# A change to a kernel

A Trainium2 kernel in raw Bass. Each change is traced through the code before it is run; then its result is given, and at the end why.

## The inputs

From the reference program:

~~~python
kernel_name = 'mk_conv_preact_d2_conv_nchw32_a29c12'
~~~

The reference program's inputs, by name, type and shape:

~~~text
x: float32 [16, 32, 256, 256]
L0_conv_w_c1: float32 [8, 32]
L0_conv_w_c2: float32 [128, 8]
L0_conv_weight1: float32 [4, 32, 32, 3, 3]
L0_conv_weight2: float32 [4, 32, 32, 3, 3]
L0_conv_weight3: float32 [4, 32, 32, 3, 3]
L1_conv_weight: float32 [32, 32, 64, 64]
L1_conv_bias: float32 [32, 1, 1]
~~~

## The kernel

This version passes the check below. Parts that the changes do not touch are left out, as marked.

~~~python
import numpy as np
import concourse.bass as bass
from concourse import mybir
from contextlib import ExitStack
P = 128
C = 32
IMG = 256
W2 = IMG + 2
E = 4
TAPS = 9
Q = 4
CHUNK = 2
# ... lines 13 to 20 left out
def constants():
# ... lines 22 to 30 left out
    masks[:, 1] = (q == 0) / WSCALE
    masks[:, 2] = (q >= 2) / (WSCALE * HALF)
    masks[:, 3] = (q <= 1) / (WSCALE * HALF)
# ... lines 34 to 40 stand in the diff
    with ExitStack() as ctx:
        sb = lambda n, s, d=f32: ctx.enter_context(nc.sbuf_tensor(n, s, d))
        ps = lambda n, s, d=f32: ctx.enter_context(nc.psum_tensor(n, s, d))
        sem = lambda n: ctx.enter_context(nc.semaphore(n))
        cst = sb("cst", [P, NCONST])
        same_group, to_group, to_channel, ident = (cst[:, i * P:(i + 1) * P] for i in range(4))
        mask = lambda i: cst[:, 5 * P + i:5 * P + i + 1]
        zero = mask(4)
        x_in = {k: sb(f"x_in_{k}", [P, 6, IMG]) for k in "CAB"}
        st_in = {k: sb(f"st_in_{k}", [P, 4, 512]) for k in "AB"}
        res = {k: sb(f"res_{k}", [P, n, IMG]) for k, n in (("C", 2), ("A", 6), ("B", 6), ("D", 4))}
        out = {k: sb(f"out_{k}", [P, n, IMG]) for k, n in (("C", 2), ("A", 6), ("B", 6), ("D", 4))}
        ring = [{k: sb(f"ring{n}_{k}", [P, 2, SLOTS * CHUNK, W2], f16) for k in "AB"} for n in range(3)]
        xn = sb("xn", [P, CHUNK, IMG])
        ex = [sb(f"ex{n}", [P, E, 6, C]) for n in range(3)]
        mixed = sb("mixed", [P, E, 6, C])
# ... lines 57 to 63 stand in the diff
        alpha = sb("alpha", [P, 3])
        final_scale = sb("final_scale", [P, 1])
        wc1_in = sb("wc1_in", [8, C])
        wc1t = sb("wc1t", [P, 8])
        wc1r = sb("wc1r", [8, P])
        wc2_in = sb("wc2_in", [P, 8])
        wc2t = sb("wc2t", [8, P])
        ones = sb("ones", [P, P])
# ... lines 72 to 78 stand in the diff
        stq = sb("stq", [P, 3])
        norm_next = sb("norm_next", [P, 2])
        norm_now = sb("norm_now", [P, 2])
# ... lines 82 to 86 left out
        mx = sb("mx", [P, C])
        lg = sb("lg", [P, C, E])
        ex_l = sb("ex_l", [P, C, E])
# ... lines 90 to 99 stand in the diff
        first_in = [sem(f"first{i}_in") for i in range(4)]
        loaded, sq_done, mx_done, sc_done, tr_done, ex_done, zeroed, dch, pch, ach, tiny, res_zeroed, rings_zeroed, passed = (
            sem(n) for n in ("loaded", "sq_done", "mx_done", "sc_done", "tr_done", "ex_done", "zeroed",
                             "dch", "pch", "ach", "tiny", "res_zeroed", "rings_zeroed", "passed"))
        x_here = {k: sem(f"x_here_{k}") for k in "CAB"}
        st_here = {k: sem(f"st_here_{k}") for k in "AB"}
        res_here = {k: sem(f"res_here_{k}") for k in "CABD"}
        stored = {k: sem(f"stored_{k}") for k in "CABD"}
        hi_ready = [sem(f"hi{n}_ready") for n in range(3)]
        lo_ready = [sem(f"lo{n}_ready") for n in range(3)]
        b_ready = [sem(f"b{n}_ready") for n in range(3)]
        conv_done = [sem(f"conv{n}_done") for n in range(3)]
        x1_ready, x1_stat, stat_read, bn1_aggr = (sem(n) for n in ("x1_ready", "x1_stat", "stat_read", "bn1_aggr"))
        w_mixed = [sem(f"w{n}_mixed") for n in range(3)]
# ... lines 114 to 122 stand in the diff
        @block.sync
        def _(sp):
            sp.dma_start(cst[:], consts).then_inc(loaded, 16)
            for n in range(3):
                sp.dma_start(stage[:, n, :], experts_d[n].rearrange("e o c h w -> (e o) (c h w)")).then_inc(loaded, 16)
# ... lines 128 to 134 stand in the diff
            xs = lambda s, q: xq[s, q]
            x1q = x1d.rearrange("s (b e) c a w -> s e a c b w", e=2)
            x1s = lambda s, q: x1q[s, q // 2, q % 2]
            xflat = x.rearrange("s c (r h) w -> s (c r) (h w)", r=4)
            def load_x(buf, s, b0, n):
                for q in range(Q):
                    sp.dma_start(x_in[buf][q * C:(q + 1) * C, 0:n, :], xs(s, q)[:, bass.ds(b0, n), :]).then_inc(x_here[buf], 16)
# ... lines 142 to 167 left out
            for half in range(2):
                with sp.Fori(half * S // 2, (half + 1) * S // 2) as s:
                    nxt = sp.snap((s + 1) % S)
                    n0 = sp.snap(s * NCH)
                    sp.wait_ge(turned, s * 8 + 1)
# ... lines 173 to 176 left out
                    with sp.Fori(0, 3) as i:
                        ni = sp.snap(n0 + i * 6)
                        for k, buf in ((0, "A"), (1, "B")):
# ... lines 180 to 182 left out
                            sp.wait_ge(lo_ready[0], ni + (3 * g + 3) + 1)
# ... lines 184 to 187 left out
                    for g, buf in ((7, "A"), (8, "B")):
                        sp.wait_ge(x1_ready, n0 + (3 * g + 1) + 1)
                        store_out(buf, s, 6 * g - 4)
                        sp.wait_ge(lo_ready[0], n0 + (3 * g + 3) + 1)
# ... lines 192 to 201 left out
                    nxt2 = sp.snap((s + 2) % S)
                    sp.wait_ge(stat_read, s * 8 + 8)
                    sp.sem_inc(passed, 1)
# ... lines 205 to 210 left out
                    sp.wait_ge(turned, s * 8 + 9)
                    r0 = sp.snap(s * ROWS - half * (M // 2)) if half else s * ROWS
                    for i, at in ((0, half), (1, 1 - half)):
                        for j in range(ROWS):
                            sp.dma_start(turned_d[bass.ds(r0 + j, 1), i, at].rearrange("a i x -> (a i) x"),
                                         w_cols[i][j * C:(j + 1) * C].rearrange("p x o -> p (x o)")).then_inc(turned_out, 16)
                    sp.wait_ge(x1_ready, n0 + NCH + 1)
# ... lines 218 to 225 stand in the diff
                    sp.wait_ge(x_here[k], 64 * (n * S + 1))
# ... lines 227 to 233 stand in the diff
        def copy_b(engine, n, slot):
            a, b = ring[n]["A"], ring[n]["B"]
            s0 = slot * CHUNK
# ... lines 237 to 249 left out
        def _(pe):
# ... lines 251 to 260 left out
            nc.tensor.matmul(prep_ps[:, 0:8], wc1r[:], cst[0:8, 3 * P:3 * P + 8], start=True, stop=True)
            nc.tensor.matmul(prep_ps2[0:8, 0:P], wc2_in[:], ident, start=True, stop=True).then_inc(tr_done, 1)
            pe.wait_ge(tiny, 2)
            def group_mean(k):
                pe.wait_ge(mean_ready, k + 1)
                nc.tensor.matmul(prep_ps[:, 0:1], same_group, mv[:, 0:1], start=True, stop=True).then_inc(gm_ready, 1)
# ... lines 267 to 273 left out
            def logits(k):
                pe.wait_ge(hid_ready, k + 1)
                nc.tensor.matmul(prep_ps2[:, 0:P], hbs[:], wc2t[:], start=True, stop=True).then_inc(log_ps, 1)
            def conv(n, t, slot, count, first):
                pe.wait_ge(b_ready[n], count + (1 + CREDIT))
                emptied = x1_ready if n == 2 else lo_ready[n + 1]
                pe.wait_ge(emptied, (count if first else count - 1) + 1)
# ... lines 281 to 321 left out
        def _(act):
# ... lines 323 to 330 left out
            def softmax_exp(k):
                act.wait_ge(lg_ready, k + 1)
                nc.scalar.activation(ex_l[:], lg[:], ACT.Exp, scale=1.0 / TEMP).then_inc(exp_ready, 1)
            def b_ring(n, slot, count):
                act.wait_ge(lo_ready[n], count + 1 + 1)
                act.wait_ge(conv_done[n], count - 2 + CREDIT)
                copy_b(nc.scalar.copy, n, slot).then_inc(b_ready[n], 1)
            def hi(n, t, edges, count):
# ... lines 339 to 349 left out
                last.then_inc(hi_ready[n], 1)
# ... lines 351 to 362 left out
            with act.Fori(0, S) as s:
                n0 = act.snap(s * NCH)
                step(n0, 2)
                with act.Fori(0, 4) as i:
                    ni = act.snap(n0 + i * 6)
# ... lines 368 to 374 left out
        def _(dve):
            n_ch = [0]
            def link(ins):
                n_ch[0] += 1
                ins.then_inc(dch, 1)
                dve.wait_ge(dch, n_ch[0])
# ... lines 381 to 387 stand in the diff
            nc.vector.memset(minus_half[:], -0.5)
            link(nc.vector.memset(ones[:], 1.0))
            ones_done = n_ch[0]
            for n in range(3):
                for counter in (conv_done[n], b_ready[n]):
                    dve.sem_inc(counter, CREDIT)
                dve.sem_inc(lo_ready[n], 1)
                dve.sem_inc(w_ready[n], 1)
            for counter in (x1_ready, x1_stat, *stored.values()):
                dve.sem_inc(counter, 1)
            nc.vector.memset(dev[:, 0:1], 0.0).then_inc(zeroed, 1)
            dve.wait_ge(ach, 1)
            link(nc.vector.tensor_scalar(alpha[:], norms[:], 1e-15, None, ALU.max))
            link(nc.vector.tensor_tensor(final_scale[:], alpha[:, 0:1], alpha[:, 1:2], ALU.mult))
            link(nc.vector.scalar_tensor_tensor(final_scale[:], final_scale[:], HALF / WSCALE, alpha[:, 2:3], ALU.mult, ALU.mult))
            link(nc.vector.reciprocal(alpha[:], alpha[:]))
            link(nc.vector.tensor_scalar(alpha[:], alpha[:], WSCALE, None, ALU.mult))
# ... lines 405 to 411 stand in the diff
                    first_stats(k - 2)
                dve.wait_ge(tr_done, k + 1)
# ... lines 414 to 421 left out
            link(nc.vector.tensor_copy(wc1t[:], prep_ps[:, 0:8]))
# ... lines 423 to 426 left out
            link(ins)
            dve.sem_inc(turned_out, 1)
            dve.sem_inc(turned, 1)
            def turn_rising(i):
                cols = bass.ds(i * 16, 16)
                nc.vector.tensor_copy(w_cols[0][:, cols, :], w_rows[:, :, cols].rearrange("p o x -> p x o")).then_inc(turned, 1)
            def turn_falling(i):
                src = w_rows[:, :, M - 16 * i:M - 16 * (i + 1):-1]
                nc.vector.tensor_copy(w_cols[1][:, 16 * i:16 * (i + 1), :], src.rearrange("p o x -> p x o")).then_inc(turned, 1)
            dk = [0]
            def chain(ins, n_before):
                dk[0] += 1
                ins.then_inc(dch, 1)
                dve.wait_ge(dch, n_before + dk[0])
            def take_mean(k, nb):
                dve.sem_inc(passed, 1)
                nc.vector.bn_aggr(mv[:], bn0[:].rearrange("p a b -> p (a b)")).then_inc(mean_ready, 1)
# ... lines 444 to 454 left out
            def take_hidden(k, nb):
                dve.wait_ge(hid_ps, k + 1)
                nc.vector.tensor_scalar(hbs[:], prep_ps[0:8, 0:P], 0.0, None, ALU.max).then_inc(hid_ready, 1)
            def take_logits(k, nb):
                dve.wait_ge(log_ps, k + 1)
                lp = prep_ps2[:, 0:P].rearrange("p (o e) -> p o e", e=E)
                chain(nc.vector.tensor_reduce(mx[:], lp, AX.X, ALU.max), nb)
                nc.vector.tensor_tensor(lg[:], lp, mx[:].unsqueeze(2).to_broadcast([P, C, E]), ALU.subtract
                                        ).then_inc(lg_ready, 1)
            def take_coeff(k, nb):
                dve.wait_ge(exp_ready, k + 1)
                chain(nc.vector.tensor_reduce(den[:], ex_l[:], AX.X, ALU.add), nb)
                chain(nc.vector.reciprocal(rden[:], den[:]), nb)
                nc.vector.tensor_tensor(coeff[:].rearrange("p e o -> p o e"), ex_l[:],
                                        rden[:].unsqueeze(2).to_broadcast([P, C, E]), ALU.mult).then_inc(coeff_ready, 1)
# ... lines 470 to 473 left out
            def lo(n, t, edges, count):
                dve.wait_ge(hi_ready[n], count + 1)
# ... lines 476 to 478 left out
                for b, k, sc in spans(n, edges, base):
                    at = lambda kind: ring[n]["A"][:, kind, slot * CHUNK + b:slot * CHUNK + b + k, 1:1 + IMG]
# ... lines 481 to 485 left out
                last.then_inc(lo_ready[n], 1)
            def x1(t, buf, at_block, uses, bn_slot, count):
# ... lines 488 to 530 left out
            with dve.Fori(0, S) as s:
# ... lines 532 to 570 left out
                dve.sem_inc(passed, 1)
                chain(nc.vector.bn_aggr(mv1_now[:], bn1[:].rearrange("p a b -> p (a b)")), nb)
                nc.vector.tensor_copy(mv1[:, bass.ds(s, 1), :].rearrange("p a b -> p (a b)"), mv1_now[:]).then_inc(bn1_aggr, 1)
                dve.wait_ge(bn1_aggr, k1)
                assert dk[0] == per_sample
        @block.gpsimd
        def _(pool):
# ... lines 578 to 586 left out
            def norms_of(k, pb):
                pool.wait_ge(stq_ready, k + 1)
                pool.sem_inc(passed, 1)
# ... lines 590 to 595 left out
                pool.sem_inc(passed, 1)
            pk = [0]
            def link(ins, before):
                pk[0] += 1
                ins.then_inc(pch, 1)
                pool.wait_ge(pch, before + pk[0])
                pool.sem_inc(passed, 1)
            def weights(n, k, pb):
# ... lines 604 to 610 left out
                pool.sem_inc(passed, 1)
            def normalise(t, buf, at_block, here, count, pb):
                if here is not None:
                    pool.wait_ge(x_here[buf], here)
                pool.wait_ge(lo_ready[0], count + 1)
                pool.wait_ge(conv_done[0], count - 2 + CREDIT)
                pool.wait_ge(b_ready[0], count - 1 + CREDIT)
                pool.sem_inc(passed, 1)
                s0 = (t % SLOTS) * CHUNK
                hi, lo = (ring[0]["A"][:, k, s0:s0 + CHUNK, 1:1 + IMG] for k in range(2))
                if t == NCH - 1:
                    nc.gpsimd.memset(ring[0]["A"][:, 0, s0:s0 + CHUNK, :].rearrange("p a b -> p (a b)").bitcast(f32), 0.0).then_inc(hi_ready[0], 1)
                    nc.gpsimd.memset(ring[0]["A"][:, 1, s0:s0 + CHUNK, :].rearrange("p a b -> p (a b)").bitcast(f32), 0.0).then_inc(lo_ready[0], 1)
                    return
                src = x_in[buf][:, at_block:at_block + CHUNK, :]
                nc.gpsimd.tensor_scalar(hi, src, norm_now[:, 0:1], norm_now[:, 1:2], ALU.mult, ALU.add).then_inc(hi_ready[0], 1)
                link(nc.gpsimd.tensor_scalar(xn[:], src, norm_now[:, 0:1], norm_now[:, 1:2], ALU.mult, ALU.add), pb)
                pool.wait_ge(hi_ready[0], count + 1)
                nc.gpsimd.tensor_tensor(lo, xn[:], hi, ALU.subtract).then_inc(lo_ready[0], 1)
            def start(k, count, here, pb):
                pool.wait_ge(lo_ready[0], count + 1)
                pool.sem_inc(passed, 1)
                link(nc.gpsimd.tensor_scalar(norm_now[:], norm_next[:], 1.0, None, ALU.mult), pb)
                for n in range(3):
                    normalise(n, "C", 2 * n, here if n == 0 else None, count + n, pb)
                    pool.wait_ge(coeff_ready, k)
                    pool.wait_ge(w_ready[n], k)
                    pool.sem_inc(passed, 1)
# ... lines 639 to 665 left out
M = 64
KY = 16
def spectral_constants():
# ... lines 669 to 671 left out
    c, s = c65[:, :M], s65[:, :M]
# ... lines 673 to 676 left out
    by_pair = np.concatenate([np.arange(0, IMG, 2), np.arange(1, IMG, 2)])
    i = np.arange(M // 2)
    ky = np.stack([i, np.where(i, M - i, M // 2)], 1).reshape(-1)
    back_h = np.concatenate([c.T[ky], s.T[ky]], 0)[:, by_pair]
    back_w = np.concatenate([(c + s).T, (c - s).T], 0) / (IMG * IMG)
# ... lines 682 to 685 left out
MW2 = 2 * (M + 1)
NH = M + 1
WAVE = 256.0
XSCALE = 64.0
OFF_W, OFF_BACK = 2 * NH, 2 * NH + 4 * MW2
OFF_GROUP = OFF_BACK + 2 * IMG
OFF_PICK = OFF_GROUP + P
NSPEC = OFF_PICK + C
ROWS = 4
ROWS = 4
def load_weights(engine, turned_d, k, t, wt, here):
    rows = turned_d[ROWS * k + t]
    if k or t:
        engine.dma_start(wt[:, t, :], rows.rearrange("a h i x -> (a h i) x")).then_inc(here, 16)
        return
    engine.dma_start(wt[0:2 * C, t, :], rows[0].rearrange("h i x -> (h i) x")).then_inc(here, 16)
# ... lines 702 to 708 stand in the diff
    with ExitStack() as ctx:
# ... lines 710 to 721 stand in the diff
        root = sb("root", [P, S])
        var = sb("var", [P, S])
        expo = sb("expo", [P, S])
        ones = sb("ones", [P, P])
        spread = sb("spread", [P, 2, S, C])
        norm = sb("norm", [P, 2, S, C])
        scale_now = [sb(f"scale_now{i}", [P, C]) for i in range(2)]
# ... lines 729 to 735 stand in the diff
        y_mid = sb("y_mid", [P, 2, C])
        fs = [sb(f"fs{i}", [P, 2, 2, 4, NS, M]) for i in range(2)]
        f_mid = sb("f_mid", [C, P])
# ... lines 739 to 749 stand in the diff
        block = ctx.enter_context(nc.Block())
        xv = x1d.rearrange("s p c a w -> s p c (a w)")
# ... lines 752 to 763 stand in the diff
            def store(half, q, last_n):
                sp.wait_ge(f_ready, last_n + 3)
                for m in range(2):
# ... lines 767 to 769 left out
            def sample(s, n, q=None):
                for g in range(8):
                    sp.wait_ge(lo_ready, 2 * n + (2 * (8 + g - NX) + 2))
                    load(s, g)
                    if isinstance(s, int) and s == 1:
# ... lines 775 to 777 left out
            def some_weights(g):
                load_weights(sp, turned_d, g // 4, g % 4, wt[g // 4], w_here)
            for k in range(1, NS):
                sample(k, (k - 1) * 8)
            with sp.Fori(0, S // NS - 1) as q:
                for k in range(NS):
                    sample(sp.snap(q * NS + (NS + k)), sp.snap(q * (NS * 8) + (NS + k - 1) * 8), None if k else q)
            store(0, S // NS - 1, (S - 1) * 8 + 3)
            store(1, S // NS - 1, (S - 1) * 8 + 7)
            for b in range(NX):
                sp.wait_ge(x_here[b], 16 * 2 * S)
            for half in range(2):
                sp.wait_ge(f_out[half], 64 * (S // NS) + 1)
            sp.wait_ge(mid_out, 16 * S + 1)
# ... lines 792 to 798 stand in the diff
            pe.wait_ge(sp_ready, 1)
            nc.tensor.matmul(bs[0][:, 0:S * C], ones[:], spread[:, 0].rearrange("p s c -> p (s c)"), start=True, stop=True)
            nc.tensor.matmul(bs[1][:, 0:S * C], ones[:], spread[:, 1].rearrange("p s c -> p (s c)"), start=True, stop=True).then_inc(pw, 1)
            def over_h(g, n):
# ... lines 803 to 808 stand in the diff
                        for a in range(2):
                            cols = slice(a * IMG + wc * P, a * IMG + (wc + 1) * P)
# ... lines 811 to 813 left out
                last.then_inc(y_ps, 1)
            def over_w(g, n):
                buf = g % 2
                pe.wait_ge(y_ready, n + 3)
                pe.wait_ge(f_ready, n + 1)
# ... lines 819 to 821 left out
                                            part_w(cs, wc), start=(k == 0), stop=(k == 3))
                last.then_inc(f_ps, 1)
# ... lines 824 to 829 stand in the diff
            def two(n, g, ahead=True):
                over_h(g + 1, n + 1)
# ... lines 832 to 836 left out
            with pe.Fori(0, S - 1) as s:
                with pe.Fori(0, 2) as i:
                    n = pe.snap(s * 8 + i * 4)
                    two(n, 0)
                    two(pe.snap(n + 2), 2)
                middle(s)
# ... lines 843 to 845 left out
            middle(S - 1)
        @block.vector
        def _(dve):
            k = [0]
            def link(ins):
                k[0] += 1
                ins.then_inc(dch, 1)
# ... lines 853 to 864 stand in the diff
            dve.wait_ge(pw, 1)
            link(nc.vector.tensor_copy(gm[:, 0], bs[0][:, 0:S]))
            link(nc.vector.tensor_tensor(dev[:], mv[:, :, 0], gm[:, 0], ALU.subtract))
            link(nc.vector.tensor_tensor(dev[:], dev[:], dev[:], ALU.mult))
            nc.vector.tensor_tensor(var[:], dev[:], mv[:, :, 1], ALU.add).then_inc(prep, 1)
            dve.wait_ge(pw, 2)
            link(nc.vector.tensor_scalar(dev[:], bs[1][:, 0:S], EPS, None, ALU.add))
            link(nc.vector.tensor_tensor(raw[:], gm[:, 0], gm[:, 0], ALU.mult))
            nc.vector.tensor_tensor(raw[:], raw[:], dev[:], ALU.add).then_inc(prep, 1)
            dve.wait_ge(pch, 2)
            link(nc.vector.tensor_tensor(gm[:, 1], gm[:, 1], raw[:], ALU.mult))
            link(nc.vector.tensor_tensor(gm[:, 1], gm[:, 1], root[:], ALU.mult))
            link(nc.vector.tensor_scalar(gm[:, 1], gm[:, 1], 1.0 / (XSCALE * WAVE), None, ALU.mult))
            link(nc.vector.tensor_scalar(gm[:, 0], root[:], XSCALE, None, ALU.mult))
# ... lines 879 to 881 left out
            nc.vector.tensor_tensor(spread[:, 1], bc(1), pb, ALU.mult).then_inc(sp_ready, 1)
            dve.wait_ge(pw, 3)
            link(nc.vector.tensor_copy(norm[:, 0].rearrange("p s c -> p (s c)"), bs[0][:, 0:S * C]))
            link(nc.vector.tensor_copy(norm[:, 1].rearrange("p s c -> p (s c)"), bs[1][:, 0:S * C]))
# ... lines 886 to 890 left out
            last.then_inc(norm_ready, 1)
            def take_scale(s, even):
                nc.vector.tensor_copy(scale_now[even][:], norm[:, 0, bass.ds(s, 1), :].rearrange("p a c -> p (a c)")).then_inc(now_ready, 1)
                dve.wait_ge(now_ready, s + 1)
            def lo(g, j, n, even):
                dve.wait_ge(hi_ready, n * 2 + (j + 1))
                part = lambda t: t[:, 2 * j:2 * j + 2, :].rearrange("p c w -> p (c w)")
                ch = 4 * g + 2 * j
                nc.vector.scalar_tensor_tensor(part(xl[g % NX]), part(xt[g % NX]), scale_now[even][:, ch:ch + 1], part(xh[g % NX]),
                                               ALU.mult, ALU.subtract).then_inc(lo_ready, 1)
            def take_y(g, n, s):
# ... lines 902 to 911 stand in the diff
            def sample(s, even, last):
                snap = (lambda v: v) if isinstance(s, int) else dve.snap
                n0 = snap(s * 8)
                for g in range(8):
                    if g == 2 and not last:
                        take_scale(snap(s + 1), 1 - even)
# ... lines 918 to 921 left out
            dve.wait_ge(norm_ready, 1)
# ... lines 923 to 926 left out
            with dve.Fori(0, S // 2 - 1) as pair:
                for even in range(2):
                    sample(dve.snap(pair * 2 + even), even, False)
# ... lines 930 to 932 left out
        def _(pool):
            pool.wait_ge(prep, 2)
            nc.gpsimd.tensor_tensor(gm[:, 1], dev[:], expo[:], ALU.pow).then_inc(pch, 1)
            nc.gpsimd.tensor_tensor(root[:], raw[:], expo[:], ALU.pow).then_inc(pch, 1)
        @block.scalar
        def _(act):
            def hi(g, n, use, even):
                act.wait_ge(x_here[g % NX], use * 16)
                act.wait_ge(y_ps, n + 1)
                for j in range(2):
                    part = lambda t: t[:, 2 * j:2 * j + 2, :].rearrange("p c w -> p (c w)")
# ... lines 944 to 949 stand in the diff
                    act.wait_ge(f_out[half], q * 64 + 1)
                act.wait_ge(f_ps, n + 3)
                rs = lambda sign: rs_now[:, sign, g:g + 1]
                made = b2[buf][:, 0:MW2].rearrange("p (t n) -> p t n", t=2)
                nc.scalar.activation(fs[half][:, 0, :, k, e, :], made[:, :, 0:M], ACT.Copy, scale=rs(0))
                nc.scalar.activation(fs[half][:, 1, 0, k, e, :], made[:, 0, M:0:-1], ACT.Copy, scale=rs(0))
                nc.scalar.activation(fs[half][:, 1, 1, k, e, :], made[:, 1, M:0:-1], ACT.Copy, scale=rs(1)).then_inc(f_ready, 1)
            def sample(s, q, e, last):
                snap = (lambda v: v) if isinstance(s, int) else act.snap
                nc.scalar.copy(rs_mid[:], gm[:, 1, bass.ds(s, 1)])
                nc.scalar.copy(rs_now[:].rearrange("p t g -> p t (g)"), rsq[:, :, bass.ds(s, 1), :].rearrange("p t s g -> p t (s g)")
                               ).then_inc(rs_ready, 1)
                act.wait_ge(rs_ready, s + 1)
                n0 = snap(s * 8)
                even = e % 2
                for g in range(9):
                    if g == 5 and not last:
# ... lines 967 to 972 stand in the diff
                act.wait_ge(mid_out, s * 16 + 1)
                nc.scalar.activation(f_mid[:].rearrange("c (t n) -> c t n", t=2),
                                     bs[0][0:C, 0:MW2].rearrange("c (t n) -> c t n", t=2)[:, :, 0:M], ACT.Copy,
                                     scale=rs_mid[0:C]).then_inc(mid_ready, 1)
                act.wait_ge(mid_ready, s + 2)
                act.dma_start(fm_d[s], f_mid[:]).then_inc(mid_out, 16)
            act.wait_ge(norm_ready, 1)
            act.wait_ge(now_ready, 1)
            for g in range(3):
                hi(g, g, 1, 0)
            with act.Fori(0, S // NS - 1) as q:
                for e in range(NS):
                    sample(act.snap(q * NS + e), q, e, False)
            for e in range(NS):
                sample(S - NS + e, S // NS - 1, e, e == NS - 1)
def build_mix(nc, f_d, fm_d, turned_d, t_d, wt, back, bias_bc, spec, bias, S):
# ... lines 989 to 991 left out
    NCK = M // 2 // T
    XQ = 16
    NQ = M // XQ
    with ExitStack() as ctx:
        sb = lambda n, s: ctx.enter_context(nc.sbuf_tensor("m_" + n, s, f32))
        ps = lambda n, s: ctx.enter_context(nc.psum_tensor("m_" + n, s, f32))
        sem = lambda n: ctx.enter_context(nc.semaphore("m_" + n))
        ft = sb("ft", [P, M, T, 2, S])
        f_raw = [sb(f"f_raw{i}", [P, T, S, M]) for i in range(2)]
        to = [sb(f"to{i}", [P, C, M]) for i in range(2)]
        half_is = sb("half_is", [P, 2])
        bank = [ps(f"bank{i}", [P, XQ, T * C]) for i in range(2)]
        f_here = [sem(f"f_here{i}") for i in range(2)]
        w_here = [sem(f"w_here{i}") for i in range(2)]
        gone = [sem(f"gone{i}") for i in range(2)]
        ft_dve, ft_act, made, taken_dve, taken_act, masks, consts_here = (
            sem(n) for n in ("ft_dve", "ft_act", "made", "taken_dve", "taken_act", "masks", "consts_here"))
# ... lines 1009 to 1011 left out
        def _(sp):
            def load_modes(k):
                own = 0 if k else 1
                for part in range(2 * own):
                    for g, modes in ((0, f_d[part, 0, :, 0]), (1, fm_d[:, :, part * M:(part + 1) * M].rearrange("b i x -> i b x"))):
                        p = slice((2 * part + g) * C, (2 * part + g + 1) * C)
                        sp.dma_start(f_raw[k % 2][p, 0], modes).then_inc(f_here[k % 2], 16)
                sp.dma_start(f_raw[k % 2][:, own:T].rearrange("p t b x -> p (t b x)"),
                             f_d[:, :, :, T * k + own:T * k + T].rearrange("a h i r b x -> (a h i) (r b x)")).then_inc(f_here[k % 2], 16)
            def store(k):
                sp.wait_ge(taken_dve, (k + 1) * NQ)
                sp.wait_ge(taken_act, (k + 1) * NQ)
                sp.dma_start(t_d[T * k:T * k + T].rearrange("t g b o x -> (t g b) (o x)"), to[k % 2][:].rearrange("p o x -> p (o x)")
                             ).then_inc(gone[k % 2], 16)
            for k in range(NCK):
# ... lines 1027 to 1030 left out
                if k >= 2:
                    sp.wait_ge(made, (k - 1) * NQ)
# ... lines 1033 to 1035 left out
                if k == 3:
                    sp.dma_start(back[:], spec[:, OFF_BACK:OFF_BACK + 2 * IMG]).then_inc(consts_here, 16)
                    sp.dma_start(bias_bc[:], bias.rearrange("c a b -> (a b) c").to_broadcast([P, C])).then_inc(consts_here, 16)
# ... lines 1039 to 1041 left out
            for i in range(2):
                sp.wait_ge(gone[i], 16 * (NCK // 2))
        @block.tensor
        def _(pe):
            for n in steps:
# ... lines 1047 to 1059 left out
                last.then_inc(made, 1)
        def quarter(n):
            return slice(n % NQ * XQ, (n % NQ + 1) * XQ)
        def modes(engine, g, n, multiply):
# ... lines 1064 to 1067 left out
        def take(engine, copy, rows, n, taken):
            k = n // NQ
            engine.wait_ge(made, n + 1)
            if k >= 2 and n % NQ == 0:
                engine.wait_ge(gone[k % 2], 16 * (k // 2))
            for t in rows:
                p = slice(t * 2 * S, (t + 1) * 2 * S)
                last = copy(to[k % 2][p, :, quarter(n)], bank[n % 2][p, :, t * C:(t + 1) * C].rearrange("p x o -> p o x"))
            last.then_inc(taken, 1)
        @block.vector
        def _(dve):
            multiply = lambda o, i, m: nc.vector.tensor_scalar(o, i, m, None, ALU.mult)
            dve.wait_ge(masks, 1)
            for n in range(NQ):
                modes(dve, 0, n, multiply).then_inc(ft_dve, 1)
            for n in steps:
                take(dve, nc.vector.tensor_copy, (0, 1), n, taken_dve)
                if n + NQ in steps:
                    modes(dve, 0, n + NQ, multiply).then_inc(ft_dve, 1)
        @block.scalar
        def _(act):
            multiply = lambda o, i, m: nc.scalar.activation(o, i, ACT.Copy, scale=m)
            act.wait_ge(masks, 1)
            for n in range(NQ):
                modes(act, 1, n, multiply).then_inc(ft_act, 1)
            for n in steps:
                take(act, nc.scalar.copy, (2, 3), n, taken_act)
                if n + NQ in steps:
                    modes(act, 1, n + NQ, multiply).then_inc(ft_act, 1)
        @block.gpsimd
        def _(pool):
            for i in range(4):
# ... lines 1100 to 1106 stand in the diff
    O_PS, O_READY, ONE = 2, 4, 1
    with ExitStack() as ctx:
        sb = lambda n, s: ctx.enter_context(nc.sbuf_tensor("i_" + n, s, f32))
        ps = lambda n, s: ctx.enter_context(nc.psum_tensor("i_" + n, s, f32))
        sem = lambda n: ctx.enter_context(nc.semaphore("i_" + n))
        back_h, back_w = back[:, 0:IMG], back[:, IMG:2 * IMG]
# ... lines 1113 to 1119 stand in the diff
        zeroed, u_ps, u_ready, o_ps, o_ready = (sem(n) for n in ("zeroed", "u_ps", "u_ready", "o_ps", "o_ready"))
        t_here = sem("t_here")
        t2_ready = [sem(f"t2_ready{i}") for i in range(2)]
        x_here = [sem(f"x_here{i}") for i in range(NB)]
        gone = [sem(f"gone{i}") for i in range(NB)]
        block = ctx.enter_context(nc.Block())
        xv = x1d.rearrange("s p c a w -> s p c (a w)")
        ov = out_d.rearrange("s c (p a) w -> s p c (a w)", p=P)
        tv = t_d.rearrange("r g s o x -> s (r g) o x")
# ... lines 1129 to 1151 stand in the diff
            for b in range(NB):
                sp.wait_ge(gone[b], 16 * 2 * S + ONE)
            sp.wait_ge(t_here, 32 * (S + 1))
        @block.tensor
        def _(pe):
            def over_ky(c, n):
                if n is not None:
                    pe.wait_ge(u_ready, n - 1 + ONE)
                nc.tensor.matmul(ub[c % 2][:, 0:IMG], t2[c // 16][:, c % 16, :], back_h, start=True, stop=True).then_inc(u_ps, 1)
            pe.wait_ge(t2_ready[0], 3)
            over_ky(0, None)
            with pe.Fori(0, S) as s:
                n0 = pe.snap(s * C)
                for c in range(C):
# ... lines 1166 to 1172 left out
                    for a in range(2):
                        last = nc.tensor.matmul(ob[c % 4][:, a * IMG:(a + 1) * IMG], u[c % 2][:, a * P:(a + 1) * P], back_w,
                                                start=True, stop=True)
                    last.then_inc(o_ps, 1)
        def spread(engine, copy, diagonal, h, half, k, used):
            engine.wait_ge(u_ps, used + ONE)
            cs = slice(8 * half, 8 * half + 8)
            ins = copy(t2[h][diagonal * M:(diagonal + 1) * M, cs, diagonal * M:(diagonal + 1) * M], tt[h * M:(h + 1) * M, cs])
            if half:
                ins.then_inc(t2_ready[h], 1)
        def spread_next(engine, copy, diagonal, c, n0, s):
            if c == 20:
                engine.wait_ge(t_here, s * 32 + 64)
            for at, h, half, used in ((20, 0, 0, 16), (24, 0, 1, 16), (28, 1, 0, 24), (31, 1, 1, 32)):
                if c == at:
                    spread(engine, copy, diagonal, h, half, s, n0 + used)
        @block.scalar
        def _(act):
            def sample(s, n0):
                for c in range(C):
                    act.wait_ge(u_ps, n0 + (c + 1) + ONE)
                    act.wait_ge(o_ps, n0 + (c - 1) + O_PS)
                    nc.scalar.copy(u[c % 2][:], ub[c % 2][:, 0:IMG]).then_inc(u_ready, 1)
                    spread_next(act, nc.scalar.copy, 0, c, n0, s)
            act.wait_ge(zeroed, 1)
            act.wait_ge(t_here, 32)
            for h in range(2):
                nc.scalar.copy(t2[h][0:M, :, 0:M], tt[h * M:(h + 1) * M]).then_inc(t2_ready[h], 1)
            with act.Fori(0, S) as s:
                sample(s, act.snap(s * C))
        @block.vector
        def _(dve):
            for counter, n in ((o_ps, O_PS), (o_ready, O_READY), *((v, ONE) for v in (u_ready, u_ps, *gone, *t2_ready))):
                dve.sem_inc(counter, n)
# ... lines 1207 to 1209 left out
            dve.wait_ge(t_here, 32)
            for h in range(2):
                nc.vector.tensor_copy(t2[h][M:P, :, M:P], tt[h * M:(h + 1) * M]).then_inc(t2_ready[h], 1)
            with dve.Fori(0, S) as s:
                n0 = dve.snap(s * C)
                for c in range(C):
                    g = c // 4
                    b = g % NB
                    if c % 4 == 0:
# ... lines 1219 to 1244 stand in the diff
    import concourse.bacc as bacc
    from concourse.bass_utils import run_bass_kernel_spmd
    nc = bacc.Bacc("TRN2", target_bir_lowering=False, num_devices=1)
    arrays = {f"in_{name}": np.ascontiguousarray(inputs[name]) for name in _INS}
    arrays["consts"] = constants()
    arrays["spec"] = spectral_constants()
# ... lines 1251 to 1255 left out
~~~

## The check

Each version is built for the chip and then run in the instruction-level simulator with its race detector on. The run must end, and the outputs must be finite and agree with the reference within bounds. A version can fail by a data race, a semaphore race, a deadlock, NaN or inf, wrong values, a read of memory that it has not written, or a refusal by the build. The simulator fills memory that was never written with NaN and refuses most reads of bytes that still belong to an earlier tile.

## Change 1, to the kernel above

~~~diff
--- before.py
+++ after.py
@@ -34,7 +34,7 @@
     groupq = (cq[:, None] // 2 == cq[None, :] // 2) / 8.0
     return np.concatenate([same_group, to_group, to_channel, ident, groupq, masks], axis=1).astype(np.float32)
 NCONST = 5 * P + 8
-def build_convs(nc, x, w_c1, w_c2, w1, w2, w3, mode_w, turned_d, consts, x1d, stats1_d, S):
+def build_convs(nc, x, w_c1, w_c2, w1, w2, w3, mode_w, turned_d, consts, spec, x1d, mv1, spec_sb, images, S):
     f32, f16 = mybir.dt.float32, mybir.dt.float16
     ALU, ACT, AX = mybir.AluOpType, mybir.ActivationFunctionType, mybir.AxisListType
     experts_d = [w1, w2, w3]
@@ -57,7 +57,7 @@
         w_now = [sb(f"w_now{n}", [P, 2, MW], f16) for n in range(3)]
         w_next = [sb(f"w_next{n}", [P, 2, MW], f16) for n in range(3)]
         stage = sb("stage", [P, 3, C * TAPS])
-        taps = sb("taps", [P, 3, 3, 5, C])
+        taps = spec_sb.rearrange("p (n x y c) -> p n x y c", n=3, x=3, y=5)
         sumsq = sb("sumsq", [P, 3])
         maxsq = sb("maxsq", [P, 3])
         norms = sb("norms", [P, 3])
@@ -72,7 +72,6 @@
         bn0 = sb("bn0", [P, 32, 6])
         bn1 = sb("bn1", [P, NCH, 6])
         mv = sb("mv", [P, 2])
-        mv1 = sb("mv1", [P, S, 2])
         mv1_now = sb("mv1_now", [P, 2])
         dev = sb("dev", [P, 2])
         me = sb("me", [P, 2])
@@ -90,10 +89,11 @@
         den = sb("den", [P, C])
         rden = sb("rden", [P, C])
         coeff = sb("coeff", [P, E, C])
-        first = sb("first", [P, 8, 512 * 4])
-        spare = first[:].rearrange("p a b -> p (a b)")
+        low = sb("low", [P, 4, 512 * 4])
+        first = lambda k: (low, images)[k // 4][:, k % 4]
+        spare = low[:].rearrange("p a b -> p (a b)")
         w_rows = spare[:, 0:C * (M + 1)].rearrange("p (o x) -> p o x", o=C)
-        w_cols = [spare[:, 2048 * (2 + i):2048 * (3 + i)].rearrange("p (x o) -> p x o", o=C) for i in range(2)]
+        w_cols = [spare[:, 2048 * (2 + i) - 1024:2048 * (3 + i) - 1024].rearrange("p (x o) -> p x o", o=C) for i in range(2)]
         bank = [[ps(f"bank{n}{i}", [P, 512]) for i in range(2)] for n in range(3)]
         prep_ps = ps("prep_ps", [P, 512])
         prep_ps2 = ps("prep_ps2", [P, 512])
@@ -114,9 +114,9 @@
         w_ready = [sem(f"w{n}_ready") for n in range(3)]
         rows_here, turned, turned_out = (sem(n) for n in ("rows_here", "turned", "turned_out"))
         mean_ready, gm_ready, e_ready, stq_ps, stq_ready, gap_ready, hid_ps, hid_ready, log_ps, lg_ready, exp_ready, \
-            coeff_ready, stored_stats = (
+            coeff_ready, next_here = (
                 sem(n) for n in ("mean_ready", "gm_ready", "e_ready", "stq_ps", "stq_ready", "gap_ready", "hid_ps",
-                                 "hid_ready", "log_ps", "lg_ready", "exp_ready", "coeff_ready", "stored_stats"))
+                                 "hid_ready", "log_ps", "lg_ready", "exp_ready", "coeff_ready", "next_here"))
         block = ctx.enter_context(nc.Block())
         def rows(t, s, r0, n):
             return t[s, :, bass.ds(r0, n, 4) if not isinstance(r0, int) else slice(r0, r0 + 4 * (n - 1) + 1, 4), :]
@@ -128,7 +128,7 @@
             sp.dma_start(wc1_in[:], w_c1).then_inc(loaded, 16)
             sp.dma_start(wc2_in[:], w_c2).then_inc(loaded, 16)
             for i in range(4):
-                sp.dma_start(first[:, 2 * i:2 * i + 2, :],
+                sp.dma_start((low, images)[i // 2][:, 2 * (i % 2):2 * (i % 2) + 2, :],
                              x[0].rearrange("c (r h) w -> (c r) (h w)", r=4)
                              [:, 4096 * i:4096 * (i + 1)].rearrange("p (a b) -> p a b", a=2)).then_inc(first_in[i], 16)
             xq = x.rearrange("s c (b q) w -> s q c b w", q=Q)
@@ -218,8 +218,9 @@
                     for q in range(Q):
                         b, n = edge(q)[1]
                         sp.dma_start(shifted(x1s, s, q, 62 + b, n), out["D"][q * C:(q + 1) * C, b:b + n, :]).then_inc(stored["D"], 16)
-            sp.wait_ge(bn1_aggr, S)
-            sp.dma_start(stats1_d, mv1[:]).then_inc(stored_stats, 16)
+            sp.dma_start(spec_sb[:, 0:NSPEC], spec).then_inc(next_here, 16)
+            for g in range(4):
+                sp.dma_start(images[:, g], x1d[0, :, 4 * g:4 * g + 4].rearrange("p c a w -> p (c a w)")).then_inc(next_here, 16)
             for k, n in (("C", 1), ("A", 5), ("B", 5), ("D", 1)):
                 sp.wait_ge(stored[k], 64 * n * S + 1)
                 if k != "D":
@@ -227,7 +228,7 @@
                 sp.wait_ge(res_here[k], 64 * (n * S + (k != "D")))
                 if k in "AB":
                     sp.wait_ge(st_here[k], 16 * (4 * S + 1))
-            sp.wait_ge(stored_stats, 16)
+            sp.wait_ge(next_here, 80)
             sp.wait_ge(turned_out, 128 * S + 1)
         def taps_view(m, n, dx):
             return taps[:, n, dx, 1 - m:5 - m, :]
@@ -381,7 +382,7 @@
             nc.vector.memset(res["C"][:], 0.0)
             nc.vector.memset(res["D"][:], 0.0).then_inc(res_zeroed, 1)
             dve.wait_ge(res_zeroed, 1)
-            link(nc.vector.memset(taps[:], 0.0))
+            link(nc.vector.memset(spec_sb, 0.0))
             dve.wait_ge(loaded, 6 * 16)
             for n in range(3):
                 nc.vector.tensor_copy(taps[:, n, :, 1:4, :], stage[:, n, :].rearrange("p (c y x) -> p x y c", y=3, x=3))
@@ -405,7 +406,7 @@
             def first_stats(k):
                 if k % 8 == 0:
                     dve.wait_ge(first_in[k // 8], 16)
-                return nc.vector.bn_stats(bn0[:, k, :], first[:, k // 4, (k % 4) * 512:(k % 4 + 1) * 512])
+                return nc.vector.bn_stats(bn0[:, k, :], first(k // 4)[:, (k % 4) * 512:(k % 4 + 1) * 512])
             for k in range(18):
                 n, m, dx = k // 6, (k // 3) % 2, k % 3
                 if k >= 2:
@@ -702,7 +703,7 @@
     for h in range(2):
         engine.dma_start(wt[(2 + h) * C:(3 + h) * C, t, :], rows[1, 1 - h]).then_inc(here, 16)
 W_DMAS = 16 * ROWS
-def build_forward(nc, x1d, stats_d, spec, f_d, fm_d, turned_d, wt, S):
+def build_forward(nc, x1d, mv, cst, images, f_d, fm_d, turned_d, wt, S):
     f32, f16 = mybir.dt.float32, mybir.dt.float16
     ALU, ACT = mybir.AluOpType, mybir.ActivationFunctionType
     NX, NS = 4, 2
@@ -710,12 +711,10 @@
         sb = lambda n, s, d=f32: ctx.enter_context(nc.sbuf_tensor("f_" + n, s, d))
         ps = lambda n, s: ctx.enter_context(nc.psum_tensor("f_" + n, s, f32))
         sem = lambda n: ctx.enter_context(nc.semaphore("f_" + n))
-        cst = sb("cst", [P, NSPEC])
         part_w = lambda cs, wc: cst[:, OFF_W + (2 * cs + wc) * MW2:OFF_W + (2 * cs + wc + 1) * MW2]
         groupq = cst[:, OFF_GROUP:OFF_GROUP + P]
         pick = cst[:, OFF_PICK:OFF_PICK + C]
         wave = sb("wave", [P, 2, 2, NH], f16)
-        mv = sb("mv", [P, S, 2])
         gm = sb("gm", [P, 2, S])
         dev = sb("dev", [P, S])
         raw = sb("raw", [P, S])
@@ -729,7 +728,7 @@
         rsq = sb("rsq", [P, 2, S, C // 4])
         rs_now = sb("rs_now", [P, 2, C // 4])
         rs_mid = sb("rs_mid", [P, 1])
-        xt = [sb(f"xt{i}", [P, 4, 2 * IMG]) for i in range(NX)]
+        xt = [images[:, i].rearrange("p (c w) -> p c w", c=4) for i in range(NX)]
         xh = [sb(f"xh{i}", [P, 4, 2 * IMG], f16) for i in range(NX)]
         xl = [sb(f"xl{i}", [P, 4, 2 * IMG], f16) for i in range(NX)]
         y = [sb(f"y{i}", [P, 2, 2, 4, M // 2]) for i in range(2)]
@@ -739,11 +738,11 @@
         b1 = [ps(f"b1{i}", [P, 2, 512]) for i in range(2)]
         b2 = [ps(f"b2{i}", [P, 512]) for i in range(2)]
         bs = [ps(f"bs{i}", [P, 512]) for i in range(2)]
-        here, pch, dch, pw, sp_ready, now_ready, prep, norm_ready, rs_ready = (
-            sem(n) for n in ("here", "pch", "dch", "pw", "sp_ready", "now_ready", "prep", "norm_ready", "rs_ready"))
+        pch, dch, pw, sp_ready, now_ready, prep, norm_ready, rs_ready = (
+            sem(n) for n in ("pch", "dch", "pw", "sp_ready", "now_ready", "prep", "norm_ready", "rs_ready"))
         x_here = [sem(f"x_here{i}") for i in range(NX)]
-        hi_ready, lo_ready, y_ps, y_ready, f_ps, f_ready = (
-            sem(n) for n in ("hi_ready", "lo_ready", "y_ps", "y_ready", "f_ps", "f_ready"))
+        hi_ready, lo_ready, y_ps, y_ready, mid_taken, f_ps, f_ready = (
+            sem(n) for n in ("hi_ready", "lo_ready", "y_ps", "y_ready", "mid_taken", "f_ps", "f_ready"))
         f_out = [sem(f"f_out{i}") for i in range(2)]
         mid_ps, mid_ready, mid_out, w_here = (
             sem(n) for n in ("mid_ps", "mid_ready", "mid_out", "w_here"))
@@ -752,12 +751,10 @@
         fv = f_d.rearrange("t m (g c) r (q s) x -> m t q c r g (s x)", c=4, s=NS)
         @block.sync
         def _(sp):
-            sp.dma_start(cst[:], spec).then_inc(here, 16)
-            sp.dma_start(mv[:], stats_d).then_inc(here, 16)
             def load(s, g):
-                sp.dma_start(xt[g % NX][:], xv[s, :, 4 * g:4 * g + 4, :]).then_inc(x_here[g % NX], 16)
+                sp.dma_start(xt[g % NX], xv[s, :, 4 * g:4 * g + 4, :]).then_inc(x_here[g % NX], 16)
             for g in range(NX):
-                load(0, g)
+                sp.sem_inc(x_here[g], 16)
             for g in range(NX, 8):
                 sp.wait_ge(lo_ready, 2 * (g - NX) + 2)
                 load(0, g)
@@ -792,7 +789,6 @@
             sp.wait_ge(w_here, 2 * W_DMAS + 32)
         @block.tensor
         def _(pe):
-            pe.wait_ge(here, 32)
             nc.tensor.matmul(bs[0][:, 0:S], groupq, mv[:, :, 0], start=True, stop=True).then_inc(pw, 1)
             pe.wait_ge(prep, 1)
             nc.tensor.matmul(bs[1][:, 0:S], groupq, var[:], start=True, stop=True).then_inc(pw, 1)
@@ -803,6 +799,7 @@
                 buf, xb = g % 2, g % NX
                 pe.wait_ge(lo_ready, n * 2 + 2)
                 pe.wait_ge(y_ready, n + 1)
+                pe.wait_ge(mid_taken, n + 1)
                 for c in range(4):
                     for wc in range(2):
                         dst = b1[buf][:, wc, c * NH:(c + 1) * NH]
@@ -824,6 +821,7 @@
             pe.wait_ge(norm_ready, 1)
             def middle(s):
                 pe.wait_ge(mid_ready, s + 1)
+                pe.wait_ge(mid_taken, s * 8 + 10)
                 for wc in range(2):
                     last = nc.tensor.matmul(bs[0][0:C, 0:MW2], y_mid[:, wc, :], part_w(0, wc), start=(wc == 0), stop=(wc == 1))
                 last.then_inc(mid_ps, 1)
@@ -853,12 +851,11 @@
                 dve.wait_ge(dch, k[0])
             for counter in (*f_out, mid_ps, mid_ready, mid_out):
                 dve.sem_inc(counter, 1)
-            for counter in (f_ps, f_ready, y_ready):
+            for counter in (f_ps, f_ready, y_ready, mid_taken):
                 dve.sem_inc(counter, 2)
             dve.sem_inc(y_ps, NX)
             nc.vector.memset(ones[:], 1.0)
             link(nc.vector.memset(expo[:], -0.5))
-            dve.wait_ge(here, 32)
             along = cst[:, 0:2 * NH].rearrange("p (a k) -> p a k", a=2)
             link(nc.vector.tensor_copy(wave[:, 0], along))
             nc.vector.tensor_tensor(wave[:, 1], along, wave[:, 0], ALU.subtract)
@@ -902,10 +899,7 @@
                 buf = g % 2
                 dve.wait_ge(y_ps, n + 1 + NX)
                 dve.wait_ge(f_ps, n + 1)
-                if g == 0:
-                    dve.wait_ge(mid_ps, s + 1)
                 made = b1[buf][:, :, 0:4 * NH].rearrange("p x (c k) -> p x c k", c=4)
-                nc.vector.tensor_copy(y_mid[:, :, 4 * g:4 * g + 4], made[:, :, :, NH - 1])
                 for wc in range(2):
                     last = nc.vector.tensor_copy(y[buf][:, wc], made[:, wc, :, 0:M].rearrange("p c (t k) -> p t c k", t=2))
                 last.then_inc(y_ready, 1)
@@ -944,6 +938,12 @@
                     ch = 4 * g + 2 * j
                     nc.scalar.activation(part(xh[g % NX]), part(xt[g % NX]), ACT.Copy, scale=scale_now[even][:, ch:ch + 1]
                                          ).then_inc(hi_ready, 1)
+            def take_mid(g, n, s):
+                act.wait_ge(y_ps, n + 1 + NX)
+                if g == 0:
+                    act.wait_ge(mid_ps, s + 1)
+                made = b1[g % 2][:, :, 0:4 * NH].rearrange("p x (c k) -> p x c k", c=4)
+                nc.scalar.copy(y_mid[:, :, 4 * g:4 * g + 4], made[:, :, :, NH - 1]).then_inc(mid_taken, 1)
             def take_f(g, n, q, e):
                 buf, half, k = g % 2, g // 4, g % 4
                 if k == 0 and e == 0:
@@ -967,6 +967,8 @@
                         act.wait_ge(now_ready, s + 2)
                     if g < 5 or g < 8 and not last:
                         hi((g + 3) % 8, n0 + (g + 3), s * 2 + ((g + 3) // 4 + 1), even if g < 5 else 1 - even)
+                    if g < 8:
+                        take_mid(g, n0 + g, s)
                     if g:
                         take_f(g - 1, n0 + (g - 1), q, e)
                 act.wait_ge(mid_ps, s + 2)
@@ -1100,7 +1102,7 @@
                 for g in range(2):
                     last = nc.gpsimd.memset(half_is[i * C:(i + 1) * C, g:g + 1], 1.0 if i % 2 == g else 0.0)
             last.then_inc(masks, 1)
-def build_inverse(nc, t_d, x1d, back, bias_bc, out_d, S):
+def build_inverse(nc, t_d, x1d, back, bias_bc, images, out_d, S):
     f32 = mybir.dt.float32
     ALU = mybir.AluOpType
     NB = 4
@@ -1113,7 +1115,9 @@
         t2 = [sb(f"t2{i}", [P, 16, P]) for i in range(2)]
         tt = sb("tt", [P, 16, M])
         u = [sb(f"u{i}", [P, IMG]) for i in range(2)]
-        xt = [sb(f"xt{i}", [P, 4, 2 * IMG]) for i in range(NB)]
+        xt = [images[:, i].rearrange("p (c w) -> p c w", c=4) for i in range(NB)]
+        channel = lambda c: (c + C // 2) % C
+        sample_of = lambda s: S - 1 - s if isinstance(s, int) else s * -1 + (S - 1)
         ot = [sb(f"ot{i}", [P, 4, 2 * IMG]) for i in range(NB)]
         ub = [ps(f"ub{i}", [P, 512]) for i in range(2)]
         ob = [ps(f"ob{i}", [P, 512]) for i in range(4)]
@@ -1129,23 +1133,26 @@
         @block.sync
         def _(sp):
             def load_t(s):
+                at = s if isinstance(s, int) else sp.snap(s)
                 for h in range(2):
-                    sp.dma_start(tt[h * M:(h + 1) * M], tv[s, :, 16 * h:16 * h + 16, :]).then_inc(t_here, 16)
-            load_t(0)
+                    k = channel(16 * h)
+                    sp.dma_start(tt[h * M:(h + 1) * M], tv[at, :, k:k + 16, :]).then_inc(t_here, 16)
+            load_t(sample_of(0))
             for g in range(NB):
-                sp.dma_start(xt[g][:], xv[0, :, 4 * g:4 * g + 4, :]).then_inc(x_here[g], 16)
+                sp.sem_inc(x_here[g], 16)
             def sample(s, n0, last):
+                now = sample_of(s) if last else sp.snap(sample_of(s))
                 for g in range(8):
                     if g == 1:
                         sp.wait_ge(t2_ready[1], 2 * S + 1 if last else sp.snap(s * 2 + 3))
-                        load_t(0 if last else sp.snap(s + 1))
+                        load_t(0 if last else sample_of(s + 1))
                     sp.wait_ge(o_ready, n0 + (4 * g + 4 + O_READY))
-                    sp.dma_start(ov[s, :, 4 * g:4 * g + 4, :], ot[g % NB][:]).then_inc(gone[g % NB], 16)
+                    k = channel(4 * g)
+                    sp.dma_start(ov[now, :, k:k + 4, :], ot[g % NB][:]).then_inc(gone[g % NB], 16)
                     if last and g >= 8 - NB:
                         continue
-                    at = s if g < 8 - NB else sp.snap(s + 1)
-                    k = 4 * ((g + NB) % 8)
-                    sp.dma_start(xt[g % NB][:], xv[at, :, k:k + 4, :]).then_inc(x_here[g % NB], 16)
+                    at = now if g < 8 - NB else sp.snap(sample_of(s + 1))
+                    sp.dma_start(xt[g % NB], xv[at, :, 4 * g:4 * g + 4, :]).then_inc(x_here[g % NB], 16)
             with sp.Fori(0, S - 1) as s:
                 sample(s, sp.snap(s * C), False)
             sample(S - 1, (S - 1) * C, True)
@@ -1219,26 +1226,27 @@
                         dve.wait_ge(x_here[b], s * 32 + (g // NB) * 16 + 16)
                         dve.wait_ge(gone[b], s * 32 + (g // NB) * 16 + ONE)
                     dve.wait_ge(o_ps, n0 + (c + 1) + O_PS)
-                    nc.vector.scalar_tensor_tensor(ot[b][:, c % 4, :], ob[c % 4][:], bias_bc[:, c:c + 1], xt[b][:, c % 4, :],
+                    nc.vector.scalar_tensor_tensor(ot[b][:, c % 4, :], ob[c % 4][:], bias_bc[:, channel(c):channel(c) + 1], xt[b][:, c % 4, :],
                                                    ALU.add, ALU.add).then_inc(o_ready, 1)
                     spread_next(dve, nc.vector.tensor_copy, 1, c, n0, s)
 def build(nc, x, w_c1, w_c2, weight1, weight2, weight3, mode_w, bias, consts, spec, out):
     f32, S = mybir.dt.float32, x.shape[0]
     scratch = lambda name, shape: nc.dram_tensor(name, shape, f32, kind="Internal").ap()
     x1 = scratch("x1", [S, P, C, 2, IMG])
-    x1_stats = scratch("x1_stats", [P, S, 2])
     modes, middle = scratch("modes", [2, 2, C, M // 2, S, M]), scratch("middle", [S, C, 2 * M])
     mixed_modes = scratch("mixed_modes", [M // 2, 2, S, C, M])
     turned = scratch("turned", [M // 2, 2, 2, C, M * C])
-    build_convs(nc, x, w_c1, w_c2, weight1, weight2, weight3, mode_w, turned, consts, x1, x1_stats, S)
     with ExitStack() as ctx:
         sb = lambda name, shape: ctx.enter_context(nc.sbuf_tensor(name, shape, f32))
+        images = sb("images", [P, 4, 8 * IMG])
+        mv1, cst = sb("x1_mv", [P, S, 2]), sb("spectral", [P, 45 * C])[:]
+        build_convs(nc, x, w_c1, w_c2, weight1, weight2, weight3, mode_w, turned, consts, spec, x1, mv1, cst, images, S)
         back, bias_bc = sb("i_back", [P, 2 * IMG]), sb("i_bias_bc", [P, C])
         with ExitStack() as inner:
             wt = [inner.enter_context(nc.sbuf_tensor(f"m_wt{i}", [P, ROWS, M * C], f32)) for i in range(2)]
-            build_forward(nc, x1, x1_stats, spec, modes, middle, turned, wt, S)
+            build_forward(nc, x1, mv1, cst, images, modes, middle, turned, wt, S)
             build_mix(nc, modes, middle, turned, mixed_modes, wt, back, bias_bc, spec, bias, S)
-        build_inverse(nc, mixed_modes, x1, back, bias_bc, out, S)
+        build_inverse(nc, mixed_modes, x1, back, bias_bc, images, out, S)
 _INS = ["x", "L0_conv_w_c1", "L0_conv_w_c2", "L0_conv_weight1", "L0_conv_weight2", "L0_conv_weight3",
         "L1_conv_weight", "L1_conv_bias"]
 def kernel(**inputs):
~~~

### Trace

1. Hunks in diff order.
- `build_convs` takes `spec, mv1, spec_sb, images`.
- `taps` becomes a view of `spec_sb`; local `mv1` goes.
- `first` splits into `low` and `images`; `w_cols` moves down 1024 floats.
- `next_here` replaces `stored_stats`; the first x loads are split over two buffers.
- The tail loads `spec_sb` and `images` instead of storing statistics; the memset target is renamed; `first_stats` indexing changes.
- `build_forward`: `cst`, `mv` and `xt` are passed in; `here` and its waits go; the first four loads become `sem_inc`.
- `mid_taken` is added; the `y_mid` copy out of `b1` moves from `take_y` (Vector) to `take_mid` (Scalar).
- `build_inverse`: `xt` views `images`; samples run backwards and channels rotate by 16.
- `build`: three outer tensors; the DRAM statistics go.

2. Shapes. `taps` needs 3·3·5·32 = 1440 floats, and "spectral" has 45·32 = 1440. NSPEC = 130+520+512+128+32 = 1322, which fits. `w_rows` is 0..2080; `w_cols` are 3072..5120 and 5120..7168 inside `low`'s 8192 floats. `first(k // 4)` for k=0..31 gives `low` 0..3, then `images` 0..3, matching `first_in[i]` covering chunks 2i and 2i+1. These are consistent.

3. Space in the mix phase, where `images` is new. S is 16: halves of S/2·ROWS rows must fill M/2 = 32. Bytes: `wt` 65536, `ft` 32768, `f_raw` 32768, `to` 16384, `half_is` 8, `back` and bias 2176, `images` 32768, `x1_mv` 128, "spectral" 5760. The sum is 188296, below 208 KiB. In convs, `low` plus `images` equals the old `first`.

4. Is `spec_sb` still being read when sp overwrites it at the convs tail? `taps_view(m, n, dx)` matches the 18 setup transposes, whose `tr_done` the Vector engine waits for. sp has waited `x1_ready, n0 + NCH + 1` of the last sample, incremented by Vector much later. The bodies of `weights` are left out, but they have `ex[n]`, shaped [P, E, 6, C], as the transposed experts. `images` was read only by setup `bn_stats`. No fault shown.

5. Is `x1d[0]` landed when the four image loads start, before the `stored` waits? Sample 0's stores lie fifteen samples back. Vector's reuse of `out` buffers should wait on `stored`, which starts at a credit of 1; those lines of `x1` are left out. The waited x1 count of sample 15 comes after that reuse. The five loads end with `sp.wait_ge(next_here, 80)` = 5·16.

6. Removed waits on `here`. `mv1` is written by Vector and closed by `dve.wait_ge(bn1_aggr, k1)`; `cst` and `images` by sp's wait of 80. The next block reads them on other engines, so this rests on the block boundary. The base kernel also needs that boundary: `back`, loaded by sp in the mix, feeds TensorE in the inverse. The printed lines show no violation here.

7. `x_here[g]` in forward: `sp.sem_inc(x_here[g], 16)` satisfies use 1. The DMA for g=4 comes only after `lo_ready` ≥ 2, which needs Scalar's first wait to have passed. Totals still reach 16·2·S. No ambiguous increment.

8. Inverse order. After forward, `images[i]` holds sample 15, channels 16+4i. The inverse starts with `sample_of(0)` = 15 and `channel(0)` = 16. At g=0 the refill is k=0 of `now`, needed at g=4, where `channel(16)` = 0. At g=4 the refill is k=16 of the next sample, needed at its g=0. The last trip skips g≥4. Bias, store slice and `load_t` use the same rotation. `s * -1 + (S - 1)` runs 15..1, then the integer 0. Values agree; the legality of a negative factor in the builder is unseen.

9. Semaphores of `mid_taken`: it begins at 2. `over_h` n waits n+1, so `take_mid` of n-2 has left `b1[n % 2]`. `middle(s)` waits 8s+10 = 2+8(s+1), all eight copies. `take_mid` at g=0 waits `mid_ps, s + 1`, so the previous `middle` has read `y_mid`. Does this cycle? At g, Scalar has issued hi up to g+3; `take_mid(g)` needs `over_h(g)`, which needs `mid_taken` of g-2 only. `over_h` for the next sample's first group needs `take_mid` of g=6, issued before `take_f(7)`. No deadlock.

10. Bank use of the moved copy. `b1[buf]` is [P, 2, 512] fp32, two banks. Scalar now runs `act.wait_ge(y_ps, n + 1 + NX)` and copies `made[:, :, :, NH - 1]`, touching both banks on all partitions. Vector runs `dve.wait_ge(y_ps, n + 1 + NX)` and copies `made[:, wc, :, 0:M]` from the same two banks. Does anything order the two reads?

11. Vector's other wait is `f_ps, n + 1`. With an initial 2, that means `over_w` through n-2, which TensorE issued before `over_h(n)`; it separates nothing. `mid_taken` is waited for only by TensorE, and Scalar never waits for `y_ready` here. For n=0, `y_ps` reaching 5 releases both; for n=9 in buffer 1, 14 releases both. Either can also be late, but no semaphore keeps them apart.

12. Is a read against a read harmless? The Trainium skill's PSUM page says no: ScalarE and VectorE reading one bank within one 32-partition quadrant at once raise `PSUM_COLLISION`, disjoint columns included, and colliding readers mostly get wrong data. Both reads cover all four quadrants. In the base kernel Vector did both copies itself, in order. The mix's `take` shares a bank between these engines but splits partitions 0-63 and 64-127, so different quadrants. The printed evacuations show no such unordered pair before the change.

13. Weighing. The data flow, counts, space and rotated order hold. One fault stands: the unordered Scalar and Vector reads of `b1`'s banks, released by the same `y_ps` value in every group. The doubt is whether the detector treats two reads as a conflict; if it does not, nothing else found fails. The forecast is a PSUM bank conflict between `take_mid` and `take_y`.

Verdict before the run: it fails with a data race (chance of passing: 45 in 100).

### Result

The version failed with a data race.

~~~text
PsumBankConflict: PSUM bank conflict (core 0): Activation READ(f_b10) and the earlier DVE READ(f_b10) both use PSUM bank 0, partitions 0-31, and nothing orders them: the earlier instruction is DVE instruction #3246 and engine Activation is only synchronized with DVE instructions through #3241.
Prior Instruction I-5305 : DVE TensorCopy wait:S[f_f_ps]>=R[DVE_tmp_5302] out=[dt.float32@f_y0_set:[[512, 128], [1, 256]]] in=[dt.float32@f_b10_set:[[1024, 128], [32, 2], [65, 4], [1, 32]]] 
Current Instruction I-5768 : ACT TensorCopy wait:S[f_mid_ps]>=R[Activation_tmp_5749] out=[dt.float32@f_y_mid_set:[[64, 128], [32, 2], [1, 4]]] in=[dt.float32@f_b10_set+64:[[1024, 128], [512, 2], [65, 4]]]  update:S[f_mid_taken]++1
~~~

## Trying a fix

Steps 10 to 12 found this: in `take_mid`, Activation's read of `f_b10` for `y_mid` is unordered against `take_y`'s DVE #3246, in bank 0, partitions 0-31. Activation knows DVE only through #3241. It must wait for `y_ready` at `n + 3`: two credits and `n + 1` finished `take_y` copies.

~~~diff
--- before.py
+++ after.py
@@ -941,4 +941,5 @@
             def take_mid(g, n, s):
                 act.wait_ge(y_ps, n + 1 + NX)
+                act.wait_ge(y_ready, n + 3)
                 if g == 0:
                     act.wait_ge(mid_ps, s + 1)
~~~

The new wait puts each Scalar read after both Vector reads of that group; `over_h(n + 2)` already waits for `mid_taken`, which orders the next use. `take_y(n)` needs only `over_h(n)`, `over_w(n - 2)` and likely `lo` up to n+2, whose `hi` precedes `take_mid(n)`, so no cycle is expected. Later y_ready increments follow in Vector order, as for `over_w`. The reversed samples of the inverse, not yet reached, are the remaining risk. Chance of passing: 84 in 100.

The patched version passed the check.

The pass confirms that ordering Scalar's `b1` read after `take_y` of the same group cures the fault. The patched version was not run on a chip. The kept `y_ps` wait in `take_mid` is now redundant, because `take_y` waits for the same count. What is given up is the overlap of the `y_mid` copy with Vector's copies of that group. The forecast's `lo` order guessed at left-out lines; the run ended without a deadlock.

## Why change 1 failed

The deciding rule is in the Trainium skill's PSUM page: accesses by two engines to one bank and quadrant at the same time collide, reads included, so semaphores must order them. That page measures wrong data and a hardware error for overlapping reads, so a chip run whose reads overlap would be harmed. In the passing kernel Vector made all of a group's copies out of `b1` itself, one after the other.

The trace in hindsight. Steps 10 to 12 decided it and hold, and so do the counts in step 11. The result settles the doubt left in step 13: the detector does treat an unordered ScalarE and VectorE read of one bank as a conflict. The patched version, which keeps the rest of the change, also shows that the negative factor of step 8 builds. Steps 4 and 5 leaned on left-out lines of `x1` and `weights`, and step 6 on the block boundary; no simulator fault arose there in the patched version.

To carry over. When one of several copies out of a PSUM tile is moved to another engine, check that semaphores order the two engines' accesses, reads and writes alike, to each bank and quadrant that both touch; waiting for the same producer does not, and disjoint columns do not help.
